# A change to a kernel

A Trainium2 kernel in Tile. Each change is traced through the code before it is run; then its result is given, and at the end why.

## The inputs

From the reference program:

~~~python
kernel_name = 'mk_adj_ffn_d2_adj_256_032f1b'
~~~

The reference program's inputs, by name, type and shape:

~~~text
x: float32 [128, 64, 256]
adj: int32 [128, 64, 64]
L0_gnn_W: float32 [256, 256]
L0_gnn_a: float32 [512, 1]
L0_ffn_router_w: float32 [8, 256]
L0_ffn_w1: float32 [8, 256, 256]
L0_ffn_b1: float32 [8, 256]
L0_ffn_w2: float32 [8, 256, 256]
L0_ffn_b2: float32 [8, 256]
L1_gnn_W: float32 [256, 256]
L1_gnn_a: float32 [512, 1]
L1_ffn_Wg: float32 [256, 8]
L1_ffn_bg: float32 [8]
L1_ffn_bias: float32 [8]
L1_ffn_W1: float32 [8, 256, 512]
L1_ffn_b1: float32 [8, 512]
L1_ffn_W2: float32 [8, 512, 256]
L1_ffn_b2: float32 [8, 256]
~~~

## The kernel

This version passes the check below. Lines that stand in the diff are not repeated here, as marked.

~~~python
from contextlib import ExitStack
import concourse.bass as bass
import concourse.tile as tile
from concourse import mybir
from concourse.masks import make_identity, make_upper_triangular
from concourse._compat import with_exitstack
F32 = mybir.dt.float32
I32 = mybir.dt.int32
AF = mybir.ActivationFunctionType
# ... lines 10 to 15 stand in the diff
KD = D // P
E = 8
TT = 4
TB = TT * P
NEG_BIG = 9000000000000000.0
LN_EPS = 1e-5
ALPHA = 0.2
SL = 256
ST = SL // P
ROW = D + 2
META = D
@with_exitstack
def adj_ffn_kernel(
    ctx: ExitStack,
    tc: tile.TileContext,
    x: bass.AP,
    adj: bass.AP,
    gnn_w: list,
    gnn_a: list,
    router: list,
    w1: list,
    b1: list,
    w2: list,
    b2: list,
    bg: bass.AP,
    gbias: bass.AP,
    out: bass.AP,
):
    nc = tc.nc
    N = x.shape[0]
    NT = N // P
    NB = N // TB
    CAP = N + SL
    SB = 2 * TB // SL
    LAG = 2
    SF = SB * LAG + E - 1
    KS = (2 * LAG + 2) * SB // 2
    HC = [w.shape[2] // P for w in w1]
    O2 = [KD * h * P for h in HC]
    OB2 = [o + h * D for o, h in zip(O2, HC)]
    OB1 = [o + D for o in OB2]
    WC = [o + h for o, h in zip(OB1, HC)]
    const = ctx.enter_context(tc.tile_pool(name="const", bufs=1))
    work = ctx.enter_context(tc.tile_pool(name="work", bufs=3))
    small = ctx.enter_context(tc.tile_pool(name="small", bufs=2))
    slot = ctx.enter_context(tc.tile_pool(name="slot", bufs=2))
    ps_c = ctx.enter_context(tc.tile_pool(name="ps_c", bufs=2, space=bass.MemoryType.PSUM))
    ps_s = ctx.enter_context(tc.tile_pool(name="ps_s", bufs=1, space=bass.MemoryType.PSUM))
    x_t = x.rearrange("(b t p) d -> b p t d", t=TT, p=P)
    adj_t = adj.rearrange("(b t p) j -> b p t j", t=TT, p=P)
    out_t = out.rearrange("(b t p) d -> b p t d", t=TT, p=P)
    def dram(name, shape):
        return nc.dram_tensor(name, shape, F32, kind="Internal").ap()
    lists = [dram(f"lists{l}", (E * CAP + E * SL, ROW)) for l in range(2)]
    res = [dram(f"res{l}", (2 * N, D)) for l in range(2)]
    xres = [dram(f"xres{l}", (N, D)) for l in range(2)]
    bcat = [dram(f"bcat{l}", (E, P, D + HC[l])) for l in range(2)]
    res_t = [r.rearrange("(b t p k) d -> b p t (k d)", t=TT, p=P, k=2) for r in res]
    xres_t = [r.rearrange("(b t p) d -> b p t d", t=TT, p=P) for r in xres]
    ident = const.tile([P, P], F32, name="ident")
    make_identity(nc, ident)
    imod = const.tile([P, NG], F32, name="imod")
    nc.gpsimd.tensor_tensor(imod, ident[:, 0:NG], ident[:, NG : 2 * NG], ALU.add)
    same = const.tile([P, P], F32, name="same")
    nc.gpsimd.memset(same, 0.0)
    for g in range(2):
        r = slice(g * NG, (g + 1) * NG)
        nc.gpsimd.memset(same[r, r], 1.0)
    before = const.tile([P, P], F32, name="before")
    make_upper_triangular(nc, before, 1.0, diag=False)
    ones = const.tile([P, P], F32, name="ones")
    nc.gpsimd.memset(ones, 1.0)
    nhalf = const.tile([P, TT], F32, name="nhalf")
    nc.gpsimd.memset(nhalf, -0.5)
    order = const.tile([P, E], F32, name="order")
    eidx = const.tile([P, E + 1], F32, name="eidx")
    start = const.tile([P, E], F32, name="start")
    upto = const.tile([P, E, E], F32, name="upto")
    nc.gpsimd.memset(upto, 0.0)
    for e in range(E):
        nc.gpsimd.memset(order[:, e : e + 1], float(E - e))
        nc.gpsimd.memset(eidx[:, e : e + 1], float(e))
        nc.gpsimd.memset(start[:, e : e + 1], float(e * CAP))
        nc.gpsimd.memset(upto[:, e, 0 : e + 1], 1.0)
    nc.gpsimd.memset(eidx[:, E : E + 1], float(E))
    def counted(name, shape, pattern, base, mult):
        ti = const.tile(shape, I32, name=f"{name}_i")
        nc.gpsimd.iota(ti, pattern=pattern, base=base, channel_multiplier=mult)
        t = const.tile(shape, F32, name=name)
        nc.vector.tensor_copy(t, ti)
        return t
    token2 = counted("token2", [P, NT], [[2 * P, NT]], 0, 2)
    steps = counted("steps", [P, KS], [[SL, KS]], 0, 0)
    snum = counted("snum", [P, SF], [[1, SF]], 0, 0)
    pad = const.tile([P, ST, ROW], F32, name="pad")
    nc.gpsimd.memset(pad, 0.0)
    nc.gpsimd.memset(pad[:, :, META : META + 1], float(2 * N))
    nc.gpsimd.memset(pad[:, :, META + 1 : META + 2], -1.0)
    pT_bd = [const.tile([P, TT, P], F32, name=f"pT_bd{i}") for i in range(3)]
    for t in pT_bd:
        nc.gpsimd.memset(t, 0.0)
    gw = []
    for l in range(2):
        gw.append(const.tile([P, KD, D + 2], F32, name=f"gw{l}"))
        av = const.tile([P, KD, 2], F32, name=f"av{l}")
        nc.sync.dma_start(
            out=gw[l][:, :, 0:D], in_=gnn_w[l].rearrange("(k p) f -> p k f", p=P)
        )
        nc.sync.dma_start(out=av, in_=gnn_a[l])
        wt = work.tile([P, KD, D], F32, tag="xt", name=f"wt{l}", bufs=2)
        for o in range(KD):
            pt = ps_c.tile([P, D], F32, tag="a", name=f"pwt{l}_{o}")
            for k in range(KD):
                nc.tensor.transpose(
                    pt[:, k * P : (k + 1) * P], gw[l][:, k, o * P : (o + 1) * P], ident
                )
            nc.vector.tensor_copy(wt[:, o, :], pt)
        for k in range(KD):
            pa = ps_c.tile([P, 2], F32, tag="a", name=f"pa{l}_{k}")
            for o in range(KD):
                nc.tensor.matmul(
                    pa,
                    lhsT=wt[:, o, k * P : (k + 1) * P],
                    rhs=av[:, o, :],
                    start=(o == 0),
                    stop=(o == KD - 1),
                )
            nc.vector.tensor_copy(gw[l][:, k, D : D + 2], pa)
    rw = []
    for l in range(2):
        t = const.tile([P, KD, E], F32, name=f"rw{l}")
        nc.sync.dma_start(out=t, in_=router[l].rearrange("(k p) e -> p k e", p=P))
        rw.append(t)
    gb2 = const.tile([P, 2, E], F32, name="gb2")
# ... lines 150 to 181 stand in the diff
            nc.scalar.activation(
                outs(t), xb[:, t, :], AF.Identity, bias=nb[:, t : t + 1], scale=rs[:, t : t + 1]
            )
    def transposed(src, tag, ptag, name):
        xt = work.tile([P, KD, TB], F32, tag=tag, name=f"xt_{name}", bufs=2)
        for k in range(KD):
            pt = ps_c.tile([P, TB], F32, tag=ptag, name=f"pt_{name}_{k}")
            for t in range(TT):
                nc.tensor.transpose(
                    pt[:, t * P : (t + 1) * P], src[:, t, k * P : (k + 1) * P], ident
                )
            if k % 2 == 0:
                nc.vector.tensor_copy(xt[:, k, :], pt)
# ... lines 195 to 206 stand in the diff
            for k in range(KD):
                nc.tensor.matmul(
                    pw,
                    lhsT=xt[:, k, t * P : (t + 1) * P],
                    rhs=gw[l][:, k, :],
                    start=(k == 0),
                    stop=(k == KD - 1),
                )
            nc.scalar.copy(wh[:, t, :], pw)
        sm2 = work.tile([P, TT, NG], F32, tag="sm2", name=f"sm2_{name}")
        nc.vector.tensor_tensor(
            sm2,
            imod.unsqueeze(1).to_broadcast([P, TT, NG]),
# ... lines 220 to 225 stand in the diff
            pe,
            lhsT=ident,
            rhs=wh[:, :, D : D + 1].to_broadcast([P, TT, NG]),
            start=False,
            stop=True,
        )
        ee = work.tile([P, TT, NG], F32, tag="ee", name=f"ee_{name}")
        if l == 1:
            nc.scalar.copy(ee, pe)
            nc.vector.scalar_tensor_tensor(ee, ee, ALPHA, ee, ALU.mult, ALU.max)
            nc.vector.tensor_tensor(ee, ee, m, ALU.add)
        else:
            nc.vector.tensor_tensor(ee, pe, m, ALU.add)
        mx = small.tile([P, TT], F32, tag="emx", name=f"emx_{name}")
        nc.vector.tensor_reduce(mx, ee, AX.X, ALU.max, negate=True)
        sm = small.tile([P, TT], F32, tag="esm", name=f"esm_{name}")
        for t in range(TT):
            nc.scalar.activation(
# ... lines 244 to 274 stand in the diff
        nc.vector.tensor_reduce(mx, lg, AX.X, ALU.max)
        eq = small.tile([P, TT, E], F32, tag="eq", name=f"eq_{name}")
        nc.vector.tensor_tensor(
            eq, lg, mx.unsqueeze(2).to_broadcast([P, TT, E]), ALU.is_equal
        )
        nc.vector.tensor_tensor(
            eq, eq, order.unsqueeze(1).to_broadcast([P, TT, E]), ALU.mult
        )
        mo = small.tile([P, TT], F32, tag="mo", name=f"mo_{name}", bufs=4)
        nc.vector.tensor_reduce(mo, eq, AX.X, ALU.max)
        oh = small.tile([P, TT, E], F32, tag="oh", name=f"oh_{name}", bufs=4)
        nc.vector.tensor_tensor(
            oh, eq, mo.unsqueeze(2).to_broadcast([P, TT, E]), ALU.is_equal
        )
        return mx, mo, oh
    cs = [const.tile([P, NT, 2], F32, name=f"cs{l}") for l in range(2)]
    base = [start, start]
    done = [None, None]
    written = [[], []]
    def unordered(group, ins, keep=()):
        tc.declare_no_dep(
# ... lines 296 to 306 stand in the diff
                nc.tensor.matmul(
                    pl[:, t, :],
                    lhsT=tT[:, k, t * P : (t + 1) * P],
                    rhs=rw[l][:, k, :],
                    start=(k == 0),
                    stop=(k == KD - 1),
                )
# ... lines 314 to 330 stand in the diff
        nc.tensor.matmul(pn[:, 1, :], lhsT=ones, rhs=mf, start=True, stop=True)
        at = small.tile([P, TT + 1, E], F32, tag="at", name=f"at_{name}", bufs=3)
        nc.vector.tensor_copy(at[:, 0, :], base[l])
        for t in range(TT):
            nc.vector.tensor_tensor(
                at[:, t + 1, :], at[:, t, :], pn[:, 1, t * E : (t + 1) * E], ALU.add
            )
        base[l] = at[:, TT, :]
        ps = small.tile([P, TT, E], F32, tag="ps", name=f"ps_{name}")
        nc.vector.tensor_tensor(
            ps, pn[:, 0, :].rearrange("p (t e) -> p t e", e=E), at[:, 0:TT, :], ALU.add
        )
        pos = small.tile([P, 2, TT], F32, tag="pos", name=f"pos_{name}")
        for k, oh in enumerate((oh1, oh2)):
            nc.vector.tensor_tensor(oh, oh, ps, ALU.mult)
# ... lines 346 to 356 stand in the diff
                ins = nc.gpsimd.indirect_dma_start(
                    out=lists[l],
                    out_offset=bass.IndirectOffsetOnAxis(ap=ix[:, k, t : t + 1], axis=0),
                    in_=tn[:, t, :],
                    in_offset=None,
                )
# ... lines 363 to 376 stand in the diff
        wr = []
        for e in range(E):
            r = nc.values_load(
                bi[0:1, e : e + 1], engines=[SP], min_val=0, max_val=E * CAP - SL,
                skip_runtime_bounds_check_because="a list ends within its room",
            )
            ins = nc.sync.dma_start(
                out=lists[l][bass.ds(r, SL), :].rearrange("(t p) d -> p t d", p=P), in_=pad
            )
            unordered(f"lists{l}", ins)
            wr.append(ins)
        written[l].append(wr)
    def plan(l, name, n, last):
        if done[l] is None:
            du = small.tile([P, E + 1], F32, tag="du", name=f"du_{name}", bufs=3)
            nc.vector.tensor_scalar(du, eidx, float(CAP // SL), None, ALU.mult)
            done[l] = du
        lf = small.tile([P, E], F32, tag="lf", name=f"lf_{name}")
        nc.vector.scalar_tensor_tensor(lf, done[l][:, 0:E], -float(SL), base[l], ALU.mult, ALU.add)
        gt = small.tile([P, E, KS], F32, tag="gt", name=f"gt_{name}")
        if not last:
            nc.vector.tensor_scalar(lf, lf, float(SL - 1), None, ALU.subtract)
        nc.vector.tensor_tensor(
            gt,
            lf.unsqueeze(2).to_broadcast([P, E, KS]),
            steps.unsqueeze(1).to_broadcast([P, E, KS]),
            ALU.is_gt,
        )
        ns = small.tile([P, E], F32, tag="ns", name=f"ns_{name}")
        nc.vector.tensor_reduce(ns, gt, AX.X, ALU.add)
        cu = small.tile([P, E, E], F32, tag="cu", name=f"cu_{name}")
        nc.vector.tensor_tensor(cu, upto, ns.unsqueeze(1).to_broadcast([P, E, E]), ALU.mult)
        cum = small.tile([P, E], F32, tag="cum", name=f"cum_{name}")
        nc.vector.tensor_reduce(cum, cu, AX.X, ALU.add)
        ge = small.tile([P, SF, E + 1], F32, tag="ge", name=f"ge_{name}")
        nc.vector.tensor_tensor(
            ge[:, 0:n, 0:E],
            cum.unsqueeze(1).to_broadcast([P, n, E]),
            snum[:, 0:n].unsqueeze(2).to_broadcast([P, n, E]),
            ALU.is_le,
        )
        es = small.tile([P, SF], F32, tag="es", name=f"es_{name}", bufs=5)
        nc.vector.tensor_reduce(es[:, 0:n], ge[:, 0:n, 0:E], AX.X, ALU.add)
        pv = small.tile([P, E + 1], F32, tag="pv", name=f"pv_{name}")
        nc.vector.tensor_tensor(pv[:, 0:E], cum, ns, ALU.subtract)
        nc.vector.tensor_scalar(pv[:, E : E + 1], eidx[:, 0:1], float(SB * LAG), None, ALU.add)
        w = small.tile([P, E + 1], F32, tag="w", name=f"w_{name}")
        nc.vector.tensor_tensor(w, done[l], pv, ALU.subtract)
        nc.vector.tensor_tensor(
            ge[:, 0:n, :],
            eidx.unsqueeze(1).to_broadcast([P, n, E + 1]),
            es[:, 0:n].unsqueeze(2).to_broadcast([P, n, E + 1]),
            ALU.is_equal,
        )
        nc.vector.tensor_tensor(
            ge[:, 0:n, :], ge[:, 0:n, :], w.unsqueeze(1).to_broadcast([P, n, E + 1]), ALU.mult
        )
        us = small.tile([P, SF], F32, tag="us", name=f"us_{name}")
        nc.vector.tensor_reduce(us[:, 0:n], ge[:, 0:n, :], AX.X, ALU.add)
        tab = small.tile([P, 2, SF], I32, tag="tab", name=f"tab_{name}", bufs=5)
        nc.vector.tensor_tensor(tab[:, 0, 0:n], us[:, 0:n], snum[:, 0:n], ALU.add)
        nc.vector.tensor_scalar(tab[:, 1, 0:n], es[:, 0:n], float(E - 1), None, ALU.min)
        if not last:
            tk = small.tile([P, E], F32, tag="tk", name=f"tk_{name}")
            nc.vector.tensor_scalar(tk, pv[:, 0:E], -1.0, float(n), ALU.mult, ALU.add)
            nc.vector.scalar_tensor_tensor(tk, tk, 0.0, ns, ALU.max, ALU.min)
            du = small.tile([P, E + 1], F32, tag="du", name=f"du2_{name}", bufs=3)
            nc.vector.tensor_copy(du[:, E : E + 1], done[l][:, E : E + 1])
            nc.vector.tensor_tensor(du[:, 0:E], done[l][:, 0:E], tk, ALU.add)
            done[l] = du
        return es, tab, sum(written[l], [])
    def fetch(l, name, s, tab, filled):
        u = nc.values_load(
            tab[0:1, 0, s : s + 1], engines=[SP], min_val=0, max_val=(E * CAP + E * SL) // SL - 1,
            skip_runtime_bounds_check_because="the plan's units are within the lists",
        )
        xg = slot.tile([P, ST, ROW], F32, tag="xg", name=f"xg_{name}", bufs=8)
        ins = nc.sync.dma_start(
            out=xg, in_=lists[l][bass.ds(u * SL, SL), :].rearrange("(t p) d -> p t d", p=P)
# ... lines 456 to 538 stand in the diff
        if l == 0:
            nc.sync.dma_start(out=xs, in_=x_t[b])
        else:
            nc.sync.dma_start(out=xs, in_=xres_t[l - 1][b])
            yb = work.tile([P, TT, 2 * D], F32, tag="yb", name=f"yb{l}_{b}", bufs=2)
            nc.sync.dma_start(out=yb, in_=res_t[l - 1][b])
        if l < 2:
            ai = work.tile([P, TT, NG], I32, tag="adj", name=f"adj{l}_{b}")
            nc.sync.dma_start(out=ai, in_=adj_t[b])
        return xs, yb, ai
    def combine(l, b, xs, yb):
        for t in range(TT):
            for k in range(2):
                nc.vector.scalar_tensor_tensor(
                    xs[:, t, :],
                    yb[:, t, k * D : (k + 1) * D],
                    cs[l - 1][:, b * TT + t, k : k + 1],
                    xs[:, t, :],
# ... lines 557 to 622 stand in the diff
    from concourse.bass_utils import run_bass_kernel_spmd as _run
    a = {n: _np.ascontiguousarray(v) for n, v in inputs.items()}
    def laid(v):
        return _np.ascontiguousarray(v)
    def scores(v):
        return laid(v.reshape(2, KD, P).transpose(2, 1, 0))
    def hidden(v):
        return laid(v.reshape(E, -1, P).transpose(2, 0, 1))
    nc = _bacc.Bacc("TRN2", target_bir_lowering=False, num_devices=1)
    arrays = {}
    def given(name, v):
        arrays[f"in_{name}_dram"] = v
        return nc.dram_tensor(
            f"in_{name}_dram", v.shape, mybir.dt.from_np(v.dtype), kind="ExternalInput"
        ).ap()
    n, g, d = a["x"].shape
    args = [
        given("x", a["x"].reshape(n * g, d)),
        given("adj", a["adj"].reshape(n * g, g)),
        [given(f"gnn_w{l}", a[f"L{l}_gnn_W"]) for l in range(2)],
        [given(f"gnn_a{l}", scores(a[f"L{l}_gnn_a"])) for l in range(2)],
        [given("router0", laid(a["L0_ffn_router_w"].T)), given("router1", a["L1_ffn_Wg"])],
        [given("w1_0", a["L0_ffn_w1"]), given("w1_1", a["L1_ffn_W1"])],
        [given("b1_0", hidden(a["L0_ffn_b1"])), given("b1_1", hidden(a["L1_ffn_b1"]))],
        [given("w2_0", a["L0_ffn_w2"]), given("w2_1", a["L1_ffn_W2"])],
        [given("b2_0", a["L0_ffn_b2"]), given("b2_1", a["L1_ffn_b2"])],
        given("bg", a["L1_ffn_bg"]),
        given("bias", a["L1_ffn_bias"]),
    ]
    out = nc.dram_tensor("out_dram", (n * g, d), F32, kind="ExternalOutput").ap()
    with tile.TileContext(nc) as tc:
        adj_ffn_kernel(tc, *args, out)
    r = _run(nc, [arrays], core_ids=[0])
    return r.results[0]["out_dram"].reshape(n, g, d)
~~~

## The check

Each version is built for the chip and then run in the instruction-level simulator with its race detector on. The run must end, and the outputs must be finite and agree with the reference within bounds. A version can fail by a data race, a semaphore race, a deadlock, NaN or inf, wrong values, a read of memory that it has not written, or a refusal by the build. The simulator fills memory that was never written with NaN and refuses most reads of bytes that still belong to an earlier tile. Tile gives a tile its slot at its first write; tiles of one tag take their slots in the order in which the code first writes them, while other ready work may be reordered; a deadlock over slots is found when the kernel is built.

## Change 1, to the kernel above

~~~diff
--- before.py
+++ after.py
@@ -10,6 +10,7 @@
 ALU = mybir.AluOpType
 AX = mybir.AxisListType
 SP = mybir.EngineType.SP
+ORDERED = {SP, mybir.EngineType.PE, mybir.EngineType.DVE, mybir.EngineType.Activation}
 P = 128
 NG = 64
 D = 256
@@ -150,32 +151,32 @@
     nc.sync.dma_start(out=gb2[:, 0, :], in_=bg.partition_broadcast(P))
     nc.sync.dma_start(out=gb2[:, 1, :], in_=gbias.partition_broadcast(P))
     def gather_biases(l):
-        q = nc.scalar
         tb = work.tile([P, E, D + HC[l]], F32, tag="b2", name=f"tb{l}", bufs=1)
-        q.dma_start(
+        nc.sync.dma_start(
             out=tb[:, :, 0:D],
             in_=b2[l].rearrange("e d -> (e d)").partition_broadcast(P).rearrange(
                 "p (e d) -> p e d", e=E
             ),
         )
-        q.dma_start(out=tb[:, :, D : D + HC[l]], in_=b1[l])
+        nc.sync.dma_start(out=tb[:, :, D : D + HC[l]], in_=b1[l])
         if l == 0:
             nc.vector.tensor_scalar(tb[:, :, 0:D], tb[:, :, 0:D], -2.0, None, ALU.add)
-        q.dma_start(out=bcat[l].rearrange("e p d -> p e d"), in_=tb)
-    def mask_of(ai, b):
-        m = work.tile([P, TT, NG], F32, tag="cap", name=f"cap_{b}")
-        nc.gpsimd.tensor_scalar(m, ai, 0.0, -NEG_BIG, ALU.is_le, ALU.mult)
-        return m
-    def layernorm(xb, outs, name):
+        return tb
+    def put_biases(l, tb):
+        nc.sync.dma_start(out=bcat[l].rearrange("e p d -> p e d"), in_=tb)
+    def ln_stats(xb, name):
         st = small.tile([P, TT, 6], F32, tag="st", name=f"st_{name}")
-        mv = small.tile([P, TT, 2], F32, tag="mv", name=f"mv_{name}")
+        mv = small.tile([P, TT, 2], F32, tag="mv", name=f"mv_{name}", bufs=4)
         for t in range(TT):
             nc.vector.bn_stats(st[:, t, :], xb[:, t, :])
             nc.vector.bn_aggr(mv[:, t, :], st[:, t, :])
         ve = small.tile([P, TT], F32, tag="ve", name=f"ve_{name}")
         nc.vector.tensor_scalar(ve, mv[:, :, 1], LN_EPS, None, ALU.add)
-        rs = small.tile([P, TT], F32, tag="rs", name=f"rs_{name}")
+        rs = small.tile([P, TT], F32, tag="rs", name=f"rs_{name}", bufs=4)
         nc.gpsimd.tensor_tensor(rs, ve, nhalf, ALU.pow)
+        return mv, rs
+    def ln_apply(xb, stats, outs, name):
+        mv, rs = stats
         nb = small.tile([P, TT], F32, tag="nb", name=f"nb_{name}")
         nc.vector.scalar_tensor_tensor(nb, mv[:, :, 0], -1.0, rs, ALU.mult, ALU.mult)
         for t in range(TT):
@@ -195,12 +196,20 @@
             else:
                 nc.scalar.copy(xt[:, k, :], pt)
         return xt
-    def attend(l, b, xb, xs, ai):
+    def attend(l, b, blk):
         name = f"g{l}_{b}"
-        m = mask_of(ai, b)
+        xs, yb, ai = blk["in"]
+        if l > 0:
+            combine(l, b, xs, yb)
+        stats = ln_stats(xs, name)
+        m = work.tile([P, TT, NG], F32, tag="cap", name=f"cap_{name}")
+        nc.gpsimd.tensor_scalar(m, ai, 0.0, -NEG_BIG, ALU.is_le, ALU.mult)
+        yield
         xn = work.tile([P, TT, D], F32, tag="xn", name=f"xn_{name}")
-        layernorm(xs, lambda t: xn[:, t, :], name)
+        ln_apply(xs, stats, lambda t: xn[:, t, :], name)
+        yield
         xt = transposed(xn, "xt", "a", name)
+        yield
         wh = work.tile([P, TT, D + 2], F32, tag="wh", name=f"wh_{name}")
         for t in range(TT):
             pw = ps_c.tile([P, D + 2], F32, tag="a", name=f"pw_{name}_{t}")
@@ -220,6 +229,7 @@
             wh[:, :, D + 1 : D + 2].to_broadcast([P, TT, NG]),
             ALU.mult,
         )
+        yield
         pe = ps_c.tile([P, TT, NG], F32, tag="a", name=f"pe_{name}")
         nc.tensor.matmul(pe, lhsT=same, rhs=sm2, start=True, stop=False)
         nc.tensor.matmul(
@@ -244,31 +254,39 @@
                 ee[:, t, :], ee[:, t, :], AF.Exp, bias=mx[:, t : t + 1],
                 accum_out=sm[:, t : t + 1],
             )
+        yield
         rc = small.tile([P, TT], F32, tag="erc", name=f"erc_{name}")
         nc.vector.reciprocal(rc, sm)
         nc.vector.tensor_tensor(ee, ee, rc.unsqueeze(2).to_broadcast([P, TT, NG]), ALU.mult)
+        yield
         pp = ps_c.tile([NG, TT, P], F32, tag="a", name=f"pp_{name}")
         for t in range(TT):
             nc.tensor.transpose(pp[:, t, :], ee[:, t, :], ident)
         pT = pT_bd[b % 3]
         nc.vector.tensor_copy(pT[0:NG, :, 0:NG], pp[:, :, 0:NG])
         nc.scalar.copy(pT[NG:P, :, NG:P], pp[:, :, NG:P])
+        yield
+        po, ex = [], []
         for h in range(TT // 2):
-            po = ps_c.tile([P, 2, D], F32, tag="a", name=f"po_{name}_{h}")
+            po.append(ps_c.tile([P, 2, D], F32, tag="a", name=f"po_{name}_{h}"))
             for j in range(2):
                 nc.tensor.matmul(
-                    po[:, j, :],
+                    po[h][:, j, :],
                     lhsT=pT[:, 2 * h + j, :],
                     rhs=wh[:, 2 * h + j, 0:D],
                     start=True,
                     stop=True,
                 )
+            ex.append(work.tile([P, 2, D], F32, tag="ex", name=f"ex_{name}_{h}"))
+            nc.scalar.activation(ex[h], po[h], AF.Exp)
+        yield
+        xb = work.tile([P, TT, D], F32, tag="xb", name=f"xb_{name}")
+        blk["xb"] = xb
+        for h in range(TT // 2):
             r = slice(2 * h, 2 * h + 2)
-            ex = work.tile([P, 2, D], F32, tag="ex", name=f"ex_{name}_{h}")
-            nc.scalar.activation(ex, po, AF.Exp)
-            nc.vector.scalar_tensor_tensor(xb[:, r, :], po, 0.0, xs[:, r, :], ALU.max, ALU.add)
+            nc.vector.scalar_tensor_tensor(xb[:, r, :], po[h], 0.0, xs[:, r, :], ALU.max, ALU.add)
             nc.vector.scalar_tensor_tensor(
-                xb[:, r, :], ex, 1.0, xb[:, r, :], ALU.min, ALU.add
+                xb[:, r, :], ex[h], 1.0, xb[:, r, :], ALU.min, ALU.add
             )
     def largest(lg, name):
         mx = small.tile([P, TT], F32, tag="mx", name=f"mx_{name}", bufs=4)
@@ -296,11 +314,19 @@
             ins.ins, group=group, keep=[i.ins for i in keep], reason="different rows"
         )
         tc.add_to_no_dep_group(group, ins.ins)
-    def route(l, b, xb):
+    def route(l, b, blk):
         name = f"r{l}_{b}"
+        xb = blk["xb"]
+        stats = ln_stats(xb, name)
+        yield
         tn = work.tile([P, TT, ROW], F32, tag="tn", name=f"tn_{name}")
-        layernorm(xb, lambda t: tn[:, t, 0:D], name)
+        ln_apply(xb, stats, lambda t: tn[:, t, 0:D], name)
+        yield
         tT = transposed(tn, "tT", "r", name)
+        if l == 0:
+            nc.gpsimd.tensor_tensor(xb, xb, tn[:, :, 0:D], ALU.add)
+        nc.gpsimd.dma_start(out=xres_t[l][b], in_=xb)
+        yield
         pl = ps_c.tile([P, TT, E], F32, tag="r", name=f"pl_{name}")
         for t in range(TT):
             for k in range(KD):
@@ -314,17 +340,32 @@
         lg = small.tile([P, TT, E], F32, tag="lg", name=f"lg_{name}")
         if l == 0:
             nc.vector.tensor_copy(lg, pl)
-            nc.gpsimd.tensor_tensor(xb, xb, tn[:, :, 0:D], ALU.add)
         else:
             nc.vector.tensor_tensor(lg, pl, gb2[:, 0:1, :].to_broadcast([P, TT, E]), ALU.add)
             nc.vector.tensor_tensor(lg, lg, gb2[:, 1:2, :].to_broadcast([P, TT, E]), ALU.add)
-        nc.gpsimd.dma_start(out=xres_t[l][b], in_=xb)
         m1, o1, oh1 = largest(lg, f"{name}a")
+        yield
         l2 = small.tile([P, TT, E], F32, tag="l2", name=f"l2_{name}")
         nc.vector.scalar_tensor_tensor(l2, oh1, -1e30, lg, ALU.mult, ALU.add)
         m2, o2, oh2 = largest(l2, f"{name}b")
         mm = small.tile([P, TT, E], F32, tag="mm", name=f"mm_{name}")
         nc.vector.tensor_tensor(mm, oh1, oh2, ALU.add)
+        q = small.tile([P, TT], F32, tag="q", name=f"q_{name}")
+        nc.vector.tensor_tensor(q, m2, m1, ALU.subtract)
+        yield
+        nc.scalar.activation(q, q, AF.Exp)
+        yield
+        r = slice(b * TT, (b + 1) * TT)
+        c1 = small.tile([P, TT], F32, tag="c1", name=f"c1_{name}")
+        nc.vector.tensor_scalar(c1, q, 1.0, None, ALU.add)
+        nc.vector.reciprocal(c1, c1)
+        nc.vector.tensor_copy(cs[l][:, r, 0:1], c1.unsqueeze(2))
+        nc.vector.tensor_tensor(cs[l][:, r, 1:2], q.unsqueeze(2), c1.unsqueeze(2), ALU.mult)
+        nc.vector.tensor_copy(tn[:, :, META : META + 1], token2[:, r].unsqueeze(2))
+        nc.vector.tensor_scalar(
+            tn[:, :, META + 1 : META + 2], o1.unsqueeze(2), -1.0, float(E), ALU.mult, ALU.add
+        )
+        yield
         pn = ps_c.tile([P, 2, TT * E], F32, tag="r", name=f"pn_{name}")
         mf = mm.rearrange("p t e -> p (t e)")
         nc.tensor.matmul(pn[:, 0, :], lhsT=before, rhs=mf, start=True, stop=True)
@@ -346,11 +387,7 @@
             nc.vector.tensor_reduce(pos[:, k, :], oh, AX.X, ALU.add)
         ix = small.tile([P, 2, TT], I32, tag="ix", name=f"ix_{name}")
         nc.vector.tensor_copy(ix, pos)
-        r = slice(b * TT, (b + 1) * TT)
-        nc.vector.tensor_copy(tn[:, :, META : META + 1], token2[:, r].unsqueeze(2))
-        nc.vector.tensor_scalar(
-            tn[:, :, META + 1 : META + 2], o1.unsqueeze(2), -1.0, float(E), ALU.mult, ALU.add
-        )
+        yield
         wr = []
         for t in range(TT):
             for k in range(2):
@@ -363,14 +400,9 @@
                 unordered(f"lists{l}", ins)
                 wr.append(ins)
         written[l].append(wr)
-        q = small.tile([P, TT], F32, tag="q", name=f"q_{name}")
-        nc.vector.tensor_tensor(q, m2, m1, ALU.subtract)
-        nc.scalar.activation(q, q, AF.Exp)
-        c1 = small.tile([P, TT], F32, tag="c1", name=f"c1_{name}")
-        nc.vector.tensor_scalar(c1, q, 1.0, None, ALU.add)
-        nc.vector.reciprocal(c1, c1)
-        nc.vector.tensor_copy(cs[l][:, r, 0:1], c1.unsqueeze(2))
-        nc.vector.tensor_tensor(cs[l][:, r, 1:2], q.unsqueeze(2), c1.unsqueeze(2), ALU.mult)
+        yield
+        if b >= LAG:
+            blk["plan"] = plan(l, f"p{l}_{b}", SB, False)
     def fill_up(l):
         bi = small.tile([P, E], I32, tag="bi", name=f"bi{l}")
         nc.vector.tensor_copy(bi, base[l])
@@ -456,83 +488,123 @@
         )
         unordered(f"lists{l}", ins, keep=filled)
         return xg
-    def run_slot(l, name, s, es, tab, xg):
-        func = AF.Gelu if l == 0 else AF.Relu
-        e = nc.values_load(
-            tab[0:1, 1, s : s + 1], engines=[SP], min_val=0, max_val=E - 1,
-            skip_runtime_bounds_check_because="the plan's experts are below E",
-        )
-        wc = slot.tile([P, WC[l]], F32, tag="wc", name=f"wc_{name}", bufs=3)
-        nc.sync.dma_start(
-            out=wc[:, 0 : O2[l]].rearrange("p (k f) -> p k f", k=KD),
-            in_=w1[l][bass.ds(e, 1), :, :].rearrange("o (k p) f -> p (o k) f", p=P),
-        )
-        nc.sync.dma_start(
-            out=wc[:, O2[l] : OB2[l]].rearrange("p (k f) -> p k f", k=HC[l]),
-            in_=w2[l][bass.ds(e, 1), :, :].rearrange("o (k p) f -> p (o k) f", p=P),
-        )
-        nc.sync.dma_start(
-            out=wc[:, OB2[l] : WC[l]],
-            in_=bcat[l][bass.ds(e, 1), :, :].rearrange("o p f -> (o p) f"),
-        )
-        to = slot.tile([P, ST], I32, tag="to", name=f"to_{name}", bufs=6)
-        nc.vector.scalar_tensor_tensor(
-            to,
-            xg[:, :, META + 1],
-            es[:, s : s + 1],
-            xg[:, :, META],
-            ALU.not_equal,
-            ALU.add,
-        )
-        px = ps_s.tile([P, KD, SL], F32, tag="px", name=f"px_{name}")
-        for k in range(KD):
+    class Slots:
+        def __init__(self, l):
+            self.l, self.all = l, []
+            self.nw = self.nx = self.nh = self.ny = 0
+        def fetch(self, ss, es, tab, filled):
+            for s in ss:
+                k = len(self.all)
+                xg = fetch(self.l, f"s{self.l}_{k}", s, tab, filled)
+                self.all.append({"s": s, "es": es, "tab": tab, "xg": xg})
+        def weights(self):
+            l, k = self.l, self.nw
+            if k == len(self.all):
+                return
+            self.nw += 1
+            sl = self.all[k]
+            e = nc.values_load(
+                sl["tab"][0:1, 1, sl["s"] : sl["s"] + 1], engines=[SP], min_val=0, max_val=E - 1,
+                skip_runtime_bounds_check_because="the plan's experts are below E",
+            )
+            wc = slot.tile([P, WC[l]], F32, tag="wc", name=f"wc_s{l}_{k}", bufs=3)
+            nc.sync.dma_start(
+                out=wc[:, 0 : O2[l]].rearrange("p (k f) -> p k f", k=KD),
+                in_=w1[l][bass.ds(e, 1), :, :].rearrange("o (k p) f -> p (o k) f", p=P),
+            )
+            nc.sync.dma_start(
+                out=wc[:, O2[l] : OB2[l]].rearrange("p (k f) -> p k f", k=HC[l]),
+                in_=w2[l][bass.ds(e, 1), :, :].rearrange("o (k p) f -> p (o k) f", p=P),
+            )
+            nc.sync.dma_start(
+                out=wc[:, OB2[l] : WC[l]],
+                in_=bcat[l][bass.ds(e, 1), :, :].rearrange("o p f -> (o p) f"),
+            )
+            sl["wc"] = wc
+        def x(self):
+            l, k = self.l, self.nx
+            if k == len(self.all) or k > self.nh:
+                return
+            self.nx += 1
+            sl = self.all[k]
+            while self.nw < min(k + 2, len(self.all)):
+                self.weights()
+            xg = sl["xg"]
+            px = ps_s.tile([P, KD, SL], F32, tag="px", name=f"px_s{l}_{k}")
+            for c in range(KD):
+                for t in range(ST):
+                    nc.tensor.transpose(
+                        px[:, c, t * P : (t + 1) * P], xg[:, t, c * P : (c + 1) * P], ident
+                    )
+            xT = slot.tile([P, KD, SL], F32, tag="xT", name=f"xT_s{l}_{k}")
+            nc.vector.tensor_copy(xT, px)
+            to = slot.tile([P, ST], I32, tag="to", name=f"to_s{l}_{k}", bufs=6)
+            nc.vector.scalar_tensor_tensor(
+                to,
+                xg[:, :, META + 1],
+                sl["es"][:, sl["s"] : sl["s"] + 1],
+                xg[:, :, META],
+                ALU.not_equal,
+                ALU.add,
+            )
+            sl["xT"], sl["to"] = xT, to
+        def h(self):
+            l, k = self.l, self.nh
+            if k == self.nx:
+                return
+            self.nh += 1
+            sl = self.all[k]
+            wc, xT = sl["wc"], sl["xT"]
+            hT = slot.tile([P, HC[l], SL], F32, tag="hT", name=f"hT_s{l}_{k}")
+            for f in range(0, HC[l], 2):
+                ph = ps_s.tile([P, 2, SL], F32, tag="ph", name=f"ph_s{l}_{k}_{f}", bufs=2)
+                for j in range(2):
+                    for c in range(KD):
+                        o = c * HC[l] * P + (f + j) * P
+                        nc.tensor.matmul(
+                            ph[:, j, :],
+                            lhsT=wc[:, o : o + P],
+                            rhs=xT[:, c, :],
+                            start=(c == 0),
+                            stop=(c == KD - 1),
+                        )
+                    nc.scalar.activation(
+                        hT[:, f + j, :], ph[:, j, :], AF.Gelu if l == 0 else AF.Relu,
+                        bias=wc[:, OB1[l] + f + j : OB1[l] + f + j + 1],
+                    )
+            sl["hT"] = hT
+            self.weights()
+        def y(self):
+            l, k = self.l, self.ny
+            if k == self.nh:
+                return
+            self.ny += 1
+            sl = self.all[k]
+            wc, hT, to = sl["wc"], sl["hT"], sl["to"]
+            py = ps_s.tile([P, ST, D], F32, tag="py", name=f"py_s{l}_{k}")
             for t in range(ST):
-                nc.tensor.transpose(
-                    px[:, k, t * P : (t + 1) * P], xg[:, t, k * P : (k + 1) * P], ident
-                )
-        xT = slot.tile([P, KD, SL], F32, tag="xT", name=f"xT_{name}")
-        nc.vector.tensor_copy(xT, px)
-        hT = slot.tile([P, HC[l], SL], F32, tag="hT", name=f"hT_{name}")
-        for f in range(0, HC[l], 2):
-            ph = ps_s.tile([P, 2, SL], F32, tag="ph", name=f"ph_{name}_{f}", bufs=2)
-            for j in range(2):
-                for k in range(KD):
-                    o = k * HC[l] * P + (f + j) * P
+                for f in range(HC[l]):
                     nc.tensor.matmul(
-                        ph[:, j, :],
-                        lhsT=wc[:, o : o + P],
-                        rhs=xT[:, k, :],
-                        start=(k == 0),
-                        stop=(k == KD - 1),
+                        py[:, t, :],
+                        lhsT=hT[:, f, t * P : (t + 1) * P],
+                        rhs=wc[:, O2[l] + f * D : O2[l] + (f + 1) * D],
+                        start=(f == 0),
+                        stop=(f == HC[l] - 1),
                     )
-                nc.scalar.activation(
-                    hT[:, f + j, :], ph[:, j, :], func,
-                    bias=wc[:, OB1[l] + f + j : OB1[l] + f + j + 1],
-                )
-        py = ps_s.tile([P, ST, D], F32, tag="py", name=f"py_{name}")
-        for t in range(ST):
-            for f in range(HC[l]):
-                nc.tensor.matmul(
-                    py[:, t, :],
-                    lhsT=hT[:, f, t * P : (t + 1) * P],
-                    rhs=wc[:, O2[l] + f * D : O2[l] + (f + 1) * D],
-                    start=(f == 0),
-                    stop=(f == HC[l] - 1),
-                )
-        ys = slot.tile([P, ST, D], F32, tag="ys", name=f"ys_{name}", bufs=4)
-        nc.vector.tensor_tensor(
-            ys, py, wc[:, OB2[l] : OB1[l]].unsqueeze(1).to_broadcast([P, ST, D]), ALU.add
-        )
-        for t in range(ST):
-            ins = nc.gpsimd.indirect_dma_start(
-                out=res[l],
-                out_offset=bass.IndirectOffsetOnAxis(ap=to[:, t : t + 1], axis=0),
-                in_=ys[:, t, :],
-                in_offset=None,
-                bounds_check=2 * N - 1,
-                oob_is_err=False,
-            )
-            unordered(f"res{l}", ins)
+            ys = slot.tile([P, ST, D], F32, tag="ys", name=f"ys_s{l}_{k}", bufs=4)
+            nc.vector.tensor_tensor(
+                ys, py, wc[:, OB2[l] : OB1[l]].unsqueeze(1).to_broadcast([P, ST, D]), ALU.add
+            )
+            for t in range(ST):
+                ins = nc.gpsimd.indirect_dma_start(
+                    out=res[l],
+                    out_offset=bass.IndirectOffsetOnAxis(ap=to[:, t : t + 1], axis=0),
+                    in_=ys[:, t, :],
+                    in_offset=None,
+                    bounds_check=2 * N - 1,
+                    oob_is_err=False,
+                )
+                unordered(f"res{l}", ins)
     def load_block(l, b):
         xs = work.tile([P, TT, D], F32, tag="xs", name=f"xs{l}_{b}")
         ai = yb = None
@@ -557,66 +629,95 @@
                     ALU.mult,
                     ALU.add,
                 )
-    def routed(l, b, xs, yb, ai):
-        if l > 0:
-            combine(l, b, xs, yb)
-        xb = work.tile([P, TT, D], F32, tag="xb", name=f"xb{l}_{b}")
-        attend(l, b, xb, xs, ai)
-        route(l, b, xb)
-    def fetched(l, b, n, p):
-        es, tab, filled = p
-        xg = [fetch(l, f"s{l}_{b}_{s}", s, tab, filled) for s in range(n)]
-        return b, es, tab, xg
-    def slots(l, now, then):
-        b, es, tab, xg = now
-        for s, rows in enumerate(xg):
-            if s == SB // 2 and then:
-                then = fetched(*then)
-            run_slot(l, f"s{l}_{b}_{s}", s, es, tab, rows)
-        return then
     def rest_of_lists(l):
         for e in range(E):
             r = E * CAP + e * SL
             nc.sync.dma_start(
                 out=lists[l][r : r + SL, :].rearrange("(t p) d -> p t d", p=P), in_=pad
             )
-    ctx.enter_context(tc.manual_schedule(engines={SP}))
-    AHEAD = 2
+    tb0 = gather_biases(0)
+    ctx.enter_context(tc.manual_schedule(engines=ORDERED))
     for l in range(2):
-        loaded = [load_block(l, b) for b in range(AHEAD)]
-        plans, now = {}, None
-        for b in range(NB):
-            routed(l, b, *loaded.pop(0))
-            if b + AHEAD < NB:
-                loaded.append(load_block(l, b + AHEAD))
-            if l == 0 and b == 0:
-                gather_biases(0)
-            if l == 0 and b == LAG + 1:
-                gather_biases(1)
+        slots = Slots(l)
+        blks = [{} for _ in range(NB)]
+        def load(b):
+            if b < NB:
+                blks[b]["in"] = load_block(l, b)
+                blks[b]["a"] = attend(l, b, blks[b])
+        def a(b, n=1):
+            if b < NB:
+                for _ in range(n):
+                    next(blks[b]["a"], None)
+        def r(b, n=1):
+            if 0 <= b < NB:
+                if "r" not in blks[b]:
+                    blks[b]["r"] = route(l, b, blks[b])
+                for _ in range(n):
+                    next(blks[b]["r"], None)
+        load(0)
+        load(1)
+        if l == 0:
+            put_biases(0, tb0)
+        a(0, 2)
+        for t in range(-1, NB):
+            n = t + 1
+            load(t + 2) if t >= 0 else None
+            if l == 0 and t == 1:
+                put_biases(1, gather_biases(1))
                 rest_of_lists(0)
+            if l == 0 and t == 2:
                 rest_of_lists(1)
-            if b >= LAG:
-                plans[b] = plan(l, f"p{l}_{b}", SB, False)
-            if b == LAG + 1:
-                now = fetched(l, LAG, SB, plans[LAG])
-            if b >= LAG + 2:
-                now = slots(l, now, (l, b - 1, SB, plans[b - 1]))
-        now = slots(l, now, (l, NB - 1, SB, plans[NB - 1]))
-        slots(l, now, None)
+            a(n)
+            slots.h()
+            a(n)
+            slots.x()
+            r(t)
+            slots.y()
+            a(n)
+            r(t)
+            slots.h()
+            a(n)
+            slots.x()
+            r(t)
+            slots.y()
+            a(n)
+            slots.h()
+            a(n)
+            r(t)
+            slots.x()
+            a(n)
+            slots.y()
+            if t - 1 >= LAG:
+                slots.fetch(range(SB), *blks[t - 1]["plan"])
+            r(t)
+            r(n)
+            r(t)
+            a(t + 2)
+            slots.h()
+            r(n)
+            slots.x()
+            r(t)
+            a(t + 2)
+            slots.y()
+            r(t)
+        slots.fetch(range(SB), *blks[NB - 1]["plan"])
         fill_up(l)
-        es, tab, filled = plan(l, f"p{l}_{NB}", SF, True)
-        xg = [fetch(l, f"s{l}_{NB}_{s}", s, tab, filled) for s in range(SB)]
-        for s in range(SF):
-            run_slot(l, f"s{l}_{NB}_{s}", s, es, tab, xg[s])
-            if s + SB < SF:
-                xg.append(fetch(l, f"s{l}_{NB}_{s + SB}", s + SB, tab, filled))
-    loaded = [load_block(2, b) for b in range(AHEAD)]
+        rest = plan(l, f"p{l}_{NB}", SF, True)
+        left = 0
+        while slots.ny < len(slots.all):
+            slots.h()
+            slots.x()
+            slots.y()
+            if left < SF and len(slots.all) - slots.nx < SB + 2:
+                slots.fetch([left], *rest)
+                left += 1
+    loaded = [load_block(2, b) for b in range(2)]
     for b in range(NB):
         xs, yb, _ = loaded.pop(0)
         combine(2, b, xs, yb)
         nc.scalar.dma_start(out=out_t[b], in_=xs)
-        if b + AHEAD < NB:
-            loaded.append(load_block(2, b + AHEAD))
+        if b + 2 < NB:
+            loaded.append(load_block(2, b + 2))
 def kernel(**inputs):
     import numpy as _np
     import concourse.bacc as _bacc
~~~

### Trace

1. Hunks in order.
- `ORDERED` adds PE, DVE and ACT to the manually scheduled engines; Pool stays free.
- `gather_biases` moves to SP and returns `tb`. `put_biases` writes `bcat`.
- `layernorm` splits into `ln_stats` and `ln_apply`, with `mv` and `rs` at `bufs=4`.
- `attend` and `route` become generators. `po` and `ex` turn into lists, and `xb` is allocated in `attend`'s last segment.
- `route` moves the xres add and store, the `q`/`c1`/`cs` work and the META writes, and ends with `plan`.
- `run_slot` becomes class `Slots` with `fetch`, `weights`, `x`, `h`, `y`.
- The main loop interleaves all of these.

2. Names. Inside the method `fetch`, the call `fetch(self.l, ...)` skips class scope and finds the outer function. `blks`, `l` and `slots` are rebound per layer before use. `def r` reuses a name that earlier held a slice, but `route`, `fill_up` and `rest_of_lists` each assign their own `r`. The context lines of `ln_apply` use `xb`, `outs`, `nb`, `rs`, all bound there.

3. Do the generators finish? `attend` has 8 yields, so 9 segments. `a(0, 2)` or the two `a(t + 2)` calls give two, and the body holds seven `a(n)`: 9. `route` has 9 yields, so 10 segments. `r(n)` occurs twice and `r(t)` eight times: 10. At t=-1, block 0 runs attend segments 3 to 9, which sets `blk["xb"]`, and only then `r(0)` reads it. At t=NB-1 all `a` calls are void and `route(NB-1)` reaches `plan`. The counts agree.

4. Is a plan there before its fetch? `blks[t - 1]["plan"]` is read when t-1>=2, and the last `r(t)` of iteration t-1 made it. Block NB-1's is read after the loop. `base[l]` at plan b holds blocks 0..b, since block b+1 reaches its `at` segment only in the next iteration. `written[l].append(wr)` precedes `plan` by one yield, so `filled` carries block b's scatters. Three blocks give 3072 entries against at most 8*255 partial rows, so at least 1032 rows, hence four full units, exist at the first plan. The later balance is the same, as each block adds 1024 and each plan takes 1024.

5. With in-order engines, a slot cycle needs a tile first written before the code of an older accessor. Take `wc`, 3 slots. At t=3 four units are fetched; `x(0)` loads weights 0 and 1. At t=4: `h(0)` loads 2, `x(1)`, `y(0)`; `h(1)` loads 3 into 0's slot, after `y(0)`. Then `x(2)`, `y(1)`, `h(2)` finds none, `x(3)`, `y(2)`, fetch 4..7, `h(3)` loads 4 over 1 after `y(1)`, `x(4)` loads 5 over 2 after `y(2)`, `y(3)`. At t=5 `h(4)` loads 6 over 3, after `y(3)`. The pattern repeats, always with the old reader earlier in the code.

6. `xg`, 8 slots. Fetching 8..11 at t=5 replaces 0..3, all read by `x`, where `to` is computed too. After the loop with F units fetched, nx=F-3; fetching up to F+3 replaces up to F-5, and F-4 is already read. In the tail, `len(slots.all) - slots.nx < SB + 2` keeps at most six outstanding after the first trips. Each trip moves h, x and y by one, so all 15 rest units are fetched before ny catches up. Closed by that guard.

7. `xT` (2): `k > self.nh` stops `x` from running more than one ahead. `hT` (2): every `h` is followed by a `y` before the next `h`. `to` has 6 and `ys` 4. `tab` and `es` have 5 slots; plan b is used through iteration b+2, so plan b+5 finds its slot free.

8. PSUM. Tags "a" and "r" use 2 banks each, `px` 1, `ph` 2, `py` 1: eight. Could the held pair `po[0]`, `po[1]` starve another "a" tile? Between segments 8 and 9 only `y`, possibly a fetch or `r` calls come; these use `ps_s` or "r". `a(t + 2)` runs segments 1 and 2, with no PSUM tile. `pp` is read in segment 7, before `po`. No cycle there.

9. `ex` on ACT and the ALU.max on DVE both read `po[h]`, one bank. The PSUM page in the Trainium skill makes simultaneous reads of one bank and quadrant by two engines a collision; both accesses are ordinary tracked Tile accesses to one tile, so semaphores order them. The accumulation groups of several matmuls in the loop (`pw`, `pe`, `pl`, `ph`, `py`) each finish inside one segment or call before another starts in their tile's bank, so no foreign `start=True` clears their bits.

10. Work tiles. `xs` (3): `load(t+2)` replaces block t-1, whose last reader ran in iteration t-2. `yb` (2): it replaces block t, combined at its first segment, earlier. `xb` (3): block n lives to route segment 3 one iteration later. `tn` (3): two live, as block n's segment 2 precedes block t's scatters. `mv` and `rs`: route(n) and attend(t+2) overlap, two live of four. `mo` and `oh` (4): one route at a time is in segments 4 to 8. `at` (3) keeps `base`. `du` (3) holds old and new. None is short.

11. Moved reads. `tn` META columns are written in segment 7 and scattered in 9. `o1` lives from 4 to 7. `q` is written on DVE, exponentiated on ACT in 6, read in 7. `xb` on Pool is updated after `ln_apply` has read it, then stored by a tracked DMA. Pool's operands are in SBUF, as they must be. `cs` is read only in the next layer.

12. Biases. `tb` has one slot: `put_biases(0, tb0)` reads it before `gather_biases(1)` at t=1. The -2.0 update on DVE lies between gather and put. First `bcat` read is at t=3 on layer 0. `rest_of_lists(0)` at t=1 waits only on block 0's already coded scatters; it and `rest_of_lists(1)` at t=2 precede any read of the extra units. The passing code's `slots` needed NB>=4, so both trips exist.

13. SBUF. Two extra `mv` of 32 bytes and two extra `rs` of 16 (32 if padded) add about 128 bytes per partition. The total is not formed here, but the growth is small.

14. Weighing: the riskiest new access is the `wc` load from `self.weights()` inside `h` under in-order queues; `slots.y()` between successive `h` calls closes it, since the displaced weights have had their last read coded. Next is `po` held over a yield, closed by the segment count. No fault was found; the forecast is a pass, with residual doubt about space.

Verdict before the run: it passes the check (chance of passing: 87 in 100).

### Result

The version passed the check. It also gave the right result on a Trainium2 chip.

## Why change 1 passed

A near version deadlocked:

~~~text
DeadlockException: Deadlock detected!
Tile xg_s0_63_6492 (needed by I-6493, InstDMACopy from kernel.py::486) is waiting for a slot of tag 'xg' of pool 'slot' (bufs=8); all of that tag's slots are held by xg_s0_55_6244, xg_s0_56_6457, xg_s0_57_6462, xg_s0_58_6467, xg_s0_59_6472, xg_s0_60_6477, xg_s0_61_6482, xg_s0_62_6487.
If the tiles on a line above must be live at the same time, raise bufs= for their tag or give some of them another tag.
  line 754, in kernel: with tile.TileContext(nc) as tc:
~~~

From that version to this one:

~~~diff
--- before.py
+++ after.py
@@ -493,6 +493,6 @@
             self.l, self.all = l, []
             self.nw = self.nx = self.nh = self.ny = 0
-        def fetch(self, name, n, es, tab, filled):
-            for s in range(n):
+        def fetch(self, ss, es, tab, filled):
+            for s in ss:
                 k = len(self.all)
                 xg = fetch(self.l, f"s{self.l}_{k}", s, tab, filled)
@@ -689,5 +689,5 @@
             slots.y()
             if t - 1 >= LAG:
-                slots.fetch(f"s{l}_{t - 1}", SB, *blks[t - 1]["plan"])
+                slots.fetch(range(SB), *blks[t - 1]["plan"])
             r(t)
             r(n)
@@ -701,15 +701,15 @@
             slots.y()
             r(t)
-        slots.fetch(f"s{l}_{NB - 1}", SB, *blks[NB - 1]["plan"])
+        slots.fetch(range(SB), *blks[NB - 1]["plan"])
         fill_up(l)
         rest = plan(l, f"p{l}_{NB}", SF, True)
-        left = SF
+        left = 0
         while slots.ny < len(slots.all):
             slots.h()
             slots.x()
             slots.y()
-            if left and len(slots.all) - slots.nx < SB:
-                slots.fetch(f"s{l}_{NB}", SF, *rest)
-                left = 0
+            if left < SF and len(slots.all) - slots.nx < SB + 2:
+                slots.fetch([left], *rest)
+                left += 1
     loaded = [load_block(2, b) for b in range(2)]
     for b in range(NB):
~~~

The weakest place is the tail loop, where leftover units are fetched into `xg` (`bufs=8`). The rule, from the code and the message: on in-order engines, the release a fetch waits for must not depend on work queued behind that fetch on SP.

Here `len(slots.all) - slots.nx < SB + 2` (SB is 4) with `slots.fetch([left], *rest)` adds one unit only while fewer than six are unread, so at most six of eight slots are needed afterwards.

The near version fetched all SF = 15 units in one call once fewer than SB were unread. Its message fits a hand run: units 0 to 55 come from the blocks, and at the call `nx` is 53. PE can still run `x` for 53 and 54, because `wc` of 53 is already loaded, and their slots go to 61 and 62. The `x` of 55 stands on PE behind `h` of 54, whose `wc` load is queued on SP behind the fetch of 63. So `xg_s0_63_6492` waits for `xg_s0_55_6244`. The message gives the tag and holders; the `wc` link is likely, read from the code.

The trace in hindsight. The forecast was right. Step 6 decided it: the tail guard "keeps at most six outstanding after the first trips", which recounts correctly. Step 5's `wc` sequence also recounts. Step 14 ranked the `wc` load riskiest; the near run broke at `xg`, with that load probably one link of the cycle.

Step 8 is false where it says "Between segments 8 and 9 only `y`, possibly a fetch or `r` calls come": the calls there are `r(t)` and `slots.x()`. The conclusion stands, since `px` is in `ps_s`.

The pass settles the doubt over space in step 13.

To carry over. When loads are batched on an in-order queue, compare the batch plus unread tiles with the tag's `bufs`, and check whether the readers that free slots need another load queued behind the batch.
